# A change to a kernel

A Trainium2 kernel in raw Bass. Each change is traced through the code before it is run; then its result is given, and at the end why.

## The inputs

The reference program's inputs, by name, type and shape:

~~~text
L0_attn_x: float32 [16, 256, 128]
L0_attn_WQ_w: float32 [128, 128]
L0_attn_WQ_b: float32 [128]
L0_attn_WK_w: float32 [128, 128]
L0_attn_WK_b: float32 [128]
L0_attn_WV_w: float32 [128, 128]
L0_attn_WV_b: float32 [128]
L0_attn_Wo_w: float32 [128, 128]
L0_attn_Wo_b: float32 [128]
L0_ffn_router_w: float32 [8, 128]
L0_ffn_w_fc: float32 [8, 128, 512]
L0_ffn_b_fc: float32 [8, 512]
L0_ffn_w_proj: float32 [8, 512, 128]
L0_ffn_b_proj: float32 [8, 128]
L0_c: float32 [16, 128]
L0_wmod: float32 [128, 768]
~~~

## The kernel

This version passes the check below. Parts that the changes do not touch are left out, as marked.

~~~python
from contextlib import ExitStack
import numpy as np
import concourse.bass as bass
from concourse import mybir
F32 = mybir.dt.float32
F32R = mybir.dt.float32r
BF16 = mybir.dt.bfloat16
U32 = mybir.dt.uint32
I32 = mybir.dt.int32
ALU = mybir.AluOpType
ACT = mybir.ActivationFunctionType
AX = mybir.AxisListType.X
B, T, D = 16, 256, 128
HEADS, DK = 16, 8
P = 128
TILES = T // P
GROUPS = HEADS // 4
ROWS = 32
PARTS = 3 * DK
EXPERTS, HID = 8, 512
HC = HID // P
NTILES = B * TILES
EPS = 1e-5
SCALE = float(DK) ** -0.5
MASKED = -1.0e30
FIRST, LAST = 4, 14
assert (LAST - FIRST) % 2 == 0
GROUP_B = (LAST - 2, B - (LAST - 2))
GROUP_TILES = [n * TILES for n in GROUP_B]
GROUP_FROM = [0, GROUP_TILES[0]]
ROW_TILES = [2 * n + EXPERTS - 1 for n in GROUP_TILES]
ROW_FROM = [0, ROW_TILES[0]]
ALL_ROW_TILES = sum(ROW_TILES)
RING = 6
ROUNDS = ALL_ROW_TILES // RING
assert ALL_ROW_TILES % RING == 0
FIRST_ROUNDS = (ROW_TILES[0] - 1) // RING
ROW = D + 2
SKIPPED = 1 << 20
ROUTE_LEN = EXPERTS + EXPERTS * EXPERTS + NTILES + ALL_ROW_TILES
RANKS_AT = 64
ROUTE_STEPS = 16
STAGE = HID + HC + D
class Step:
    def __init__(self, t, i=None, u=0):
        self.t, self.i, self.u = t, i, u
    def has(self, d):
        return 0 <= self.t + d < B
    def value(self, d, per, n):
        first = (self.t + d) * per + n
        if self.i is None:
            return first
        return self.i * (2 * per) + first
    def wait(self, eng, sem, d, per, n):
        if self.t + d >= 0:
            eng.wait_ge(sem, self.value(d, per, n))
    def slot_wait(self, eng, sems, d):
        b = self.t + d
        n = 16 * (b // 2 + 1)
        eng.wait_ge(sems[b % 2], n if self.i is None else self.i * 16 + n)
    def hold(self, eng, sem, d, per, n, passed):
        if self.t + d >= 0:
            eng.wait_ge(sem, self.value(d, per, n))
            if self.i is not None:
                eng.sem_inc(passed, 1)
    def pick(self, ap, axis, d):
        b = self.t + d
        if self.i is None:
            index = [slice(None)] * len(ap.shape)
            index[axis] = b
            return ap[tuple(index)]
        names = [f"x{n}" for n in range(len(ap.shape))]
        left = " ".join("(tt uu)" if n == axis else x for n, x in enumerate(names))
        right = " ".join("tt uu" if n == axis else x for n, x in enumerate(names))
        v = ap.rearrange(f"{left} -> {right}", uu=2)
        index = [slice(None)] * len(v.shape)
        index[axis] = bass.ds(self.i + b // 2, 1)
        index[axis + 1] = b % 2
        v = v[tuple(index)]
        names = [f"y{n}" for n in range(len(v.shape))]
        new = names[:axis] + [f"(y{axis} y{axis + 1})"] + names[axis + 2:]
        return v.rearrange(f"{' '.join(names)} -> {' '.join(new)}")
def steps(eng, emit):
    for t in range(-1, FIRST):
        emit(Step(t))
    with eng.Fori(0, (LAST - FIRST) // 2) as i:
        for u in range(2):
            emit(Step(FIRST + u, i, u))
    for t in range(LAST, B + 2):
        emit(Step(t))
USES = {
    -1: [("qm0", -1), ("qm1", -1)], 1: [("heads0", -2)], 2: [("heads1", -2)], 3: [("k0", 0), ("q0", 0)],
    4: [("k1", 0)], 5: [("q1", 0), ("attnT", -2)], 6: [("zT", 1)], 7: [("wo", -2)],
    8: [("qkv0", 1)], 9: [("qkv1", 1)], 11: [("z2T", -2)], 13: [("router", -2)],
}
MISC = [use for slot in sorted(USES) for use in USES[slot]]
MAX_AT = {5: (0, 1), 6: (2, 3), 7: (4, 5), 8: (6, 7), 9: (8, 9), 10: (10, 11), 11: (12, 13), 12: (14, 15)}
BANK = {name: n % 2 for n, (name, _) in enumerate(MISC)}
def before(name, s):
    at = [n for n, (x, _) in enumerate(MISC) if x == name][0]
    bank = at % 2
    for back in range(0, 3):
        for n in range(len(MISC) - 1, -1, -1):
            if n % 2 != bank or (back == 0 and n >= at):
                continue
            x, d = MISC[n]
            if 0 <= s.t - back + d < B:
                return x, d - back
    return None
def block_program(nc, x, c_t, wmod, wqkv, bqkv, wo, bo, router, w_fc, b_fc, w_proj, b_proj,
                  cos, sin, ident, causal, route, places, blank, out):
    with ExitStack() as ctx:
        def sb(name, shape, dt=F32):
            return ctx.enter_context(nc.sbuf_tensor(name, shape, dt))
        def psum(name):
            return ctx.enter_context(nc.psum_tensor(name, [P, 512], F32))
        def sem(name):
            return ctx.enter_context(nc.semaphore(name))
        def parted(name, shapes):
            sizes = [int(np.prod(shape)) for shape in shapes]
            whole = sb(name, [P, sum(sizes)])
            parts, at = [], 0
            for shape, size in zip(shapes, sizes):
                dims = [f"x{n}" for n in range(len(shape))]
                kw = {d: v for d, v in zip(dims[1:], shape[1:])}
                parts.append(whole[:, at:at + size].rearrange(f"p ({' '.join(dims)}) -> p {' '.join(dims)}", **kw))
                at += size
            return whole, parts
# ... lines 129 to 172 left out
        maxima = sb("maxima", [P, TILES, HEADS])
# ... lines 174 to 176 left out
        heads_t = [heads_ts[:, n] for n in range(2)]
# ... lines 178 to 187 left out
        rows = sb("rows", [P, NTILES, ROW])
# ... lines 189 to 213 left out
        def over_of(t, size):
            flat = t[:].rearrange("p " + " ".join(f"x{n}" for n in range(len(t.shape) - 1)) + " -> p ("
                                  + " ".join(f"x{n}" for n in range(len(t.shape) - 1)) + ")")
            return flat[:, 0:size]
        wmod_s = over_of(heads_ts, 6 * D)
        staged_all = over_of(v_wides, 3 * STAGE).rearrange("p (n c) -> p n c", n=3)
        staged = [staged_all[:, n] for n in range(3)]
        act_all = over_of(early_b, 2 * HID).rearrange("p (n c t) -> p n c t", n=2, c=HC)
        act = [act_all[:, n] for n in range(2)]
        small = over_of(probs, RING * ROW + RING * D + 4 * D)
        row_in_all = small[:, 0:RING * ROW].rearrange("p (n r) -> p n r", n=RING)
        row_in = [row_in_all[:, n] for n in range(RING)]
        y_out_all = small[:, RING * ROW:RING * (ROW + D)].rearrange("p (n d) -> p n d", n=RING)
        y_out = [y_out_all[:, n] for n in range(RING)]
        row_t_all = small[:, RING * (ROW + D):RING * (ROW + D) + 2 * P].rearrange("p (n d) -> p n d", n=2)
        row_t = [row_t_all[:, n] for n in range(2)]
        y_biased = [small[:, RING * (ROW + D) + (2 + n) * P:RING * (ROW + D) + (3 + n) * P] for n in range(2)]
        y_pair = [over_of(t, 8 * T).rearrange("p (b a k d) -> p b a k d", b=4, a=TILES, k=2)
                  for t in (heads_ts, early_a)]
        sums = over_of(early_c, 4 * T).rearrange("p (n a d) -> p n a d", n=4, a=TILES)
        y_sum = [sums[:, n] for n in range(2)]
        y_gated = [sums[:, 2 + n] for n in range(2)]
        misc = [psum(f"misc{n}") for n in range(2)]
        ps_max = [psum(f"ps_max{n}") for n in range(2)]
        ps_sc = [psum(f"ps_sc{n}") for n in range(2)]
        ps_pv = [psum(f"ps_pv{n}") for n in range(2)]
        gate_dram = nc.dram_tensor("gate_rows", [B, 4 * D], F32).ap()
        sorted_dram = nc.dram_tensor("sorted_rows", [ALL_ROW_TILES * P, ROW], F32).ap()
        result_dram = nc.dram_tensor("results", [B * T * 2, D], F32).ap()
        names = """loaded_a loaded_b loaded_c loaded_o loaded_w gate_out gate_in zeroed
        masks_ready c_exp_done c_den_done c_sig_done silu_done mod_mm gate_mm mod_done sign_done neg_done size_done gate_done
        stats_done moments_done eps_done rstd_done z_done zt_done ht_done qkv_mm qkv_done
        rope_done roped_done q_high k_high q_low k_low k_tr q_tr k_stacked q_stacked v_done
        max_mm max_done shift_high shifts_done qm_tr qm_stacked score_mm exp_done pv_mm heads_done
        heads_tr rsum_done attn_done attn_tr attn_t_done wo_mm wo_bias wo_gated x1_done x1_kept dve_passed pool_passed
        stats2_done moments2_done eps2_done rstd2_done z2_done z2_tr h2_done router_mm logits_done
        row_scaled rows_done blank_out top_done at_done gap_done gap_exp_done route_step shared
        chosen_done rank_mm ranks_read slots_done sorted_a sorted_b expert_done
        x_turned row_t_done staged_done up_mm gelu_done down_mm y_biased y_done
        y_summed y_gated final_done written sp_passed tails_done""".split()
        S = {n: sem(n) for n in names}
# ... lines 255 to 277 left out
        def expert_at(i, u):
            v = expert_of[:].rearrange("o (i u) -> o i u", u=RING)
            return v[:, bass.ds(i + u // RING, 1), u % RING]
        def halves(v, m):
            return v.rearrange("p a (g f i) -> p a g f i", f=2, i=4)[:, :, :, m, :]
# ... lines 283 to 326 left out
            def load_row(i, u):
                if not isinstance(i, int):
                    sp.wait_ge(y_sent[u], i * 16)
                    sp.sem_inc(S["sp_passed"], 1)
                elif i > 0:
                    sp.wait_ge(y_sent[u], 16 * i)
                sp.dma_start(row_in[u], sorted_v[:, bass.ds(i, 1), u, :].rearrange("p i r -> p (i r)")
                             ).then_inc(row_loaded[u], 16)
            def load_pairs(n):
                if n >= 2:
                    sp.wait_ge(S["y_summed"], 4 * (n - 1))
                for b in range(4):
                    sp.dma_start(y_pair[n % 2][:, b].rearrange("p a k d -> p a (k d)"), pair_v[:, 4 * n + b]
                                 ).then_inc(pairs_in[n], 16)
            def store(n):
                sp.wait_ge(S["final_done"], 4 * (n + 1))
                sp.dma_start(out_v[:, 4 * n:4 * n + 4].rearrange("p b a d -> p (b a) d"),
                             x1[:, 4 * n:4 * n + 4].rearrange("p b a d -> p (b a) d")).then_inc(S["written"], 16)
# ... lines 345 to 373 left out
        def _(pool):
# ... lines 375 to 385 left out
            def tails(group, k):
                js = slice(GROUP_FROM[group], GROUP_FROM[group] + GROUP_TILES[group])
                nc.gpsimd.tensor_copy(rows[:, js, D:D + 1].rearrange("p n o -> p (n o)"), share[:, k, js]).then_inc(S["tails_done"], 1)
                nc.gpsimd.tensor_copy(rows[:, js, D + 1:D + 2].bitcast(U32).rearrange("p n o -> p (n o)"),
                                      places_s[:, k, js]).then_inc(S["tails_done"], 1)
                pool.wait_ge(S["tails_done"], 4 * group + 2 * k + 2)
            def sort_rows(group, k, tiles, signal):
                for n in tiles:
                    nc.gpsimd.indirect_dma_start(
                        sorted_dram, bass.IndirectOffsetOnAxis(ap=slots[:, k, n:n + 1], axis=0),
                        rows[:, n, :], None).then_inc(S[signal], 16)
            def emit(s):
                if s.t == LAST + 1:
# ... lines 399 to 428 left out
                if s.has(-2):
# ... lines 430 to 439 left out
                    nc.gpsimd.tensor_tensor(s.pick(rows_v, 1, -2)[:, :, 0:D], row_scaled[:],
                                            m[:, 3 * D:4 * D].rearrange("p (o d) -> p o d", o=1).broadcast_to(wide),
                                            ALU.add).then_inc(S["rows_done"], 1)
                if s.has(1):
                    s.hold(pool, S["qkv_done"], 1, 2, 2, S["pool_passed"])
# ... lines 445 to 459 left out
            def send(i, u):
                pool.wait_ge(S["y_done"], i * RING + (u + 1))
                if not isinstance(i, int):
                    pool.sem_inc(S["pool_passed"], 1)
                nc.gpsimd.indirect_dma_start(
                    result_dram, bass.IndirectOffsetOnAxis(ap=row_in[u][:, D + 1:D + 2].bitcast(U32), axis=0),
                    y_out[u], None, bounds_check=B * T * 2 - 1, oob_is_err=False).then_inc(y_sent[u], 16)
# ... lines 467 to 478 left out
        def _(act_e):
            act_e.wait_ge(S["loaded_a"], 32)
            nc.scalar.activation(c_exp[:], c_s[:], ACT.Exp, scale=-1.0).then_inc(S["c_exp_done"], 1)
            def gap_exponential(group):
                js = slice(GROUP_FROM[group], GROUP_FROM[group] + GROUP_TILES[group])
                act_e.wait_ge(S["gap_done"], group + 1)
                nc.scalar.activation(gap_exp[:, js], gap[:, js], ACT.Exp).then_inc(S["gap_exp_done"], 1)
            def emit(s):
                def high_parts(n):
                    s.wait(act_e, S["roped_done"], 0, 1, 1)
                    if s.t == 0:
                        act_e.wait_ge(S["zeroed"], 8)
                    which, parts, slots, name, old = (
                        (1, k_parts, (0, 2), "k_high", "k_tr"), (0, q_parts, (0, 1), "q_high", "qm_tr"))[n]
                    s.wait(act_e, S[old], -1, 2, 2)
                    src = roped.rearrange("p a (w h d) -> p a w h d", w=2, h=HEADS)[:, :, which]
                    for slot in slots:
                        nc.scalar.activation(parts[:, :, :, slot * DK:(slot + 1) * DK], src,
                                             ACT.Copy).then_inc(S[name], 1)
                def exp(h):
                    s.wait(act_e, S["score_mm"], -1, 16, h + 1)
                    if h >= 8:
                        s.wait(act_e, S["pv_mm"], -1, 4, h // 4 - 1)
                    else:
                        s.wait(act_e, S["pv_mm"], -2, 4, h // 4 + 3)
                    nc.scalar.activation(probs[:, h % 8, :], ps_sc[h % 2][:, 0:384], ACT.Exp,
                                         scale=SCALE).then_inc(S["exp_done"], 1)
                def heads_out(g, d):
                    s.wait(act_e, S["pv_mm"], d, 4, g + 1)
                    s.wait(act_e, S["heads_tr"], d - 2, 2, 2)
                    nc.scalar.activation(heads_t[(s.t + d) % 2][:, g, :], ps_pv[g % 2][:, 0:T],
                                         ACT.Copy).then_inc(S["heads_done"], 1)
                def take_out(name):
                    bank = misc[BANK[name]]
                    if name[:2] == "qm":
                        n = int(name[2])
                        s.wait(act_e, S["qm_tr"], -1, 2, n + 1)
                        s.wait(act_e, S["score_mm"], -2, 16, 16)
                        nc.scalar.activation(qm_stack[:, 2 * n:2 * n + 2, :].rearrange("p g t -> p (g t)"),
                                             bank[:], ACT.Copy).then_inc(S["qm_stacked"], 1)
                    elif name in ("k0", "k1", "q0", "q1"):
                        which, n = name[0], int(name[1])
                        s.wait(act_e, S[f"{which}_tr"], 0, 2, n + 1)
                        dst = k_stack[s.t % 2] if which == "k" else q_stack
                        if which == "k":
                            s.wait(act_e, S["score_mm"], -2, 16, 16)
                        else:
                            s.wait(act_e, S["max_mm"], -1, 16, 16)
                        nc.scalar.activation(dst[:, 2 * n:2 * n + 2, :].rearrange("p g t -> p (g t)"),
                                             bank[:], ACT.Copy).then_inc(S[f"{which}_stacked"], 1)
                    elif name == "attnT":
                        s.wait(act_e, S["attn_tr"], -2, 1, 1)
                        s.wait(act_e, S["wo_mm"], -3, 1, 1)
                        nc.scalar.activation(attn_t[:], bank[:, 0:T], ACT.Copy).then_inc(S["attn_t_done"], 1)
                    elif name == "zT":
                        s.wait(act_e, S["zt_done"], 1, 1, 1)
                        s.wait(act_e, S["qkv_mm"], 0, 2, 2)
                        if s.t == -1:
                            act_e.wait_ge(S["mod_done"], 4)
                        m = s.pick(mod[:], 1, 1)
                        nc.scalar.activation(h_t[:], bank[:, 0:T], ACT.Identity,
                                             bias=m[:, 0:1], scale=m[:, 1:2]).then_inc(S["ht_done"], 1)
                    elif name == "z2T":
                        s.wait(act_e, S["z2_tr"], -2, 1, 1)
                        s.wait(act_e, S["router_mm"], -3, 1, 1)
                        m = s.pick(mod[:], 1, -2)
                        nc.scalar.activation(h2_now, bank[:, 0:T], ACT.Identity,
                                             bias=m[:, 2:3], scale=m[:, 3:4]).then_inc(S["h2_done"], 1)
# ... lines 547 to 562 left out
            def gelu(i, u):
                act_e.wait_ge(S["up_mm"], i * RING + (u + 1))
                act_e.wait_ge(S["down_mm"], i * RING + (u + 1))
                for hc in range(HC):
                    nc.scalar.activation(act[u % 2][:, hc, :], ps_sc[u % 2][:, hc * P:(hc + 1) * P], ACT.Gelu_apprx_tanh,
                                         bias=staged[u % 3][:, HID + hc:HID + hc + 1]).then_inc(S["gelu_done"], 1)
            act_e.wait_ge(S["x1_done"], B)
            act_e.wait_ge(S["roped_done"], B)
# ... lines 571 to 576 left out
        def _(dve):
# ... lines 578 to 596 left out
            nc.vector.tensor_scalar(gate_sign[:], g, 0.0, 2.0, ALU.is_ge, ALU.mult).then_inc(S["sign_done"], 1)
            nc.vector.tensor_scalar(gate_neg[:], g, -1.0, 0.25, ALU.mult, ALU.max).then_inc(S["neg_done"], 1)
            dve.wait_ge(S["neg_done"], 1)
            nc.vector.tensor_tensor(gate_size[:], g, gate_neg[:], ALU.max).then_inc(S["size_done"], 1)
            dve.wait_ge(S["sign_done"], 1)
            dve.wait_ge(S["size_done"], 1)
            nc.vector.tensor_scalar_add(gate_row[:, 2 * D:3 * D], ps_max[1][0:B, 2 * D:3 * D], 1.0).then_inc(S["gate_done"], 1)
            nc.vector.tensor_copy(gate_row[:, 3 * D:4 * D], ps_max[1][0:B, 3 * D:4 * D]).then_inc(S["gate_done"], 1)
            nc.vector.scalar_tensor_tensor(out=gate_row[:, 0:2 * D], in0=gate_sign[:], scalar=-1.0, in1=gate_size[:],
                                           op0=ALU.add, op1=ALU.mult).then_inc(S["gate_done"], 1)
            def statistics(s, d, src, st, mo, sd, md):
                for a in range(TILES):
                    nc.vector.bn_stats(st[:, a, :], src[:, a, :]).then_inc(S[sd], 1)
                s.hold(dve, S[sd], d, 2, 2, S["dve_passed"])
                for a in range(TILES):
                    nc.vector.bn_aggr(mo[:, a, :], st[:, a, :]).then_inc(S[md], 1)
            def normalise(s, d, src, mo, rs, zz, rd, zd, readers):
                s.wait(dve, S[rd], d, 1, 1)
                s.wait(dve, S[readers], d - 1, 1, 1)
                if readers == "z2_tr":
                    s.wait(dve, S["row_scaled"], d - 1, 1, 1)
                for a in range(TILES):
                    nc.vector.tensor_scalar(zz[:, a, :], src[:, a, :], mo[:, a, 0:1], rs[:, a:a + 1],
                                            ALU.subtract, ALU.mult).then_inc(S[zd], 1)
            def find_top(tiles):
                lg = logits[:].rearrange("p b (a e) -> p (b a) e", a=TILES)
                for n in tiles:
                    nc.vector.max(top[:, n, :], lg[:, n, :]).then_inc(S["top_done"], 1)
                dve.wait_ge(S["top_done"], tiles[-1] + 1)
                for n in tiles:
                    nc.vector.max_index(top_at[:, n, :], top[:, n, :], lg[:, n, :]).then_inc(S["at_done"], 1)
            def choose(group):
# ... lines 629 to 638 left out
                to = slice(js.start + group, js.stop + group)
                nc.vector.tensor_tensor(chosen[:, to], hot[:, 0, js], hot[:, 1, js], ALU.add).then_inc(S["chosen_done"], 1)
            def read_ranks(group, bank):
                dve.wait_ge(S["rank_mm"], group + 1)
                n = (GROUP_TILES[group] + 1) * EXPERTS
                to = slice(GROUP_FROM[group] + group, GROUP_FROM[group] + group + GROUP_TILES[group] + 1)
                nc.vector.tensor_copy(ranks[:, to].rearrange("p n e -> p (n e)"), bank[:, RANKS_AT:RANKS_AT + n]
                                      ).then_inc(S["ranks_read"], 1)
            def place(group):
# ... lines 648 to 660 left out
                nc.vector.reciprocal(first, gap_den[:, js]).then_inc(S["shared"], 1)
                nc.vector.tensor_reduce(tiles_of[:], over[:, :, 0:nt], AX, ALU.add).then_inc(S["route_step"], 1)
                dve.wait_ge(S["shared"], 2 * group + 1)
                nc.vector.tensor_tensor(share[:, 1, js], first, gap_exp[:, js],
# ... lines 665 to 670 left out
                dve.wait_ge(S["route_step"], done + 4)
                nc.vector.tensor_reduce(base_0[:], ahead[:], AX, ALU.add).then_inc(S["route_step"], 1)
                dve.wait_ge(S["route_step"], done + 5)
                nc.vector.tensor_scalar_add(base[:], base_0[:], float(ROW_FROM[group])).then_inc(S["route_step"], 1)
# ... lines 675 to 683 left out
                for k in range(2):
                    nc.vector.tensor_reduce(slot_f[:, k, js], slot_hot[:, k, js], AX, ALU.add).then_inc(S["route_step"], 1)
                dve.wait_ge(S["route_step"], done + 11)
                nc.vector.tensor_copy(slots[:, :, js], slot_f[:, :, js]).then_inc(S["slots_done"], 1)
# ... lines 688 to 692 left out
                dve.wait_ge(S["route_step"], done + 12)
                nc.vector.tensor_reduce(reached_n[:, ts], reached[:, 0:ROW_TILES[group]], AX, ALU.add).then_inc(S["route_step"], 1)
                dve.wait_ge(S["route_step"], done + 13)
                nc.vector.tensor_scalar_add(expert_of[:, ts], reached_n[:, ts], -1.0).then_inc(S["expert_done"], 1)
            def emit(s):
                def rope_sum():
                    s.wait(dve, S["rope_done"], 0, 5, 5)
                    s.wait(dve, S["q_high"], -1, 2, 2)
                    nc.vector.tensor_tensor(roped, rope_a, rope_b, ALU.add).then_inc(S["roped_done"], 1)
                def low_parts(n):
                    which, parts, of, to, high, low = (
                        (1, k_parts, 0, 1, "k_high", "k_low"), (0, q_parts, 0, 2, "q_high", "q_low"))[n]
                    s.wait(dve, S[high], 0, 2, 2)
                    src = roped.rearrange("p a (w h d) -> p a w h d", w=2, h=HEADS)[:, :, which]
                    nc.vector.tensor_tensor(parts[:, :, :, to * DK:(to + 1) * DK], src,
                                            parts[:, :, :, of * DK:(of + 1) * DK].bitcast(F32),
                                            ALU.subtract).then_inc(S[low], 1)
                def divide(a):
                    s.wait(dve, S["heads_tr"], -2, 2, a + 1)
                    m = misc[BANK[f"heads{a}"]][:].rearrange("p (h r) -> p h r", h=HEADS)
                    nc.vector.reciprocal(rsum[:, a, :], m[:, :, DK]).then_inc(S["rsum_done"], 1)
                    s.wait(dve, S["rsum_done"], -2, 2, a + 1)
                    s.wait(dve, S["attn_tr"], -3, 1, 1)
                    nc.vector.tensor_tensor(attn[:, a], m[:, :, 0:DK],
                                            rsum[:, a, :].rearrange("p (h o) -> p h o", o=1).broadcast_to([P, HEADS, DK]),
                                            ALU.mult).then_inc(S["attn_done"], 1)
                def residual():
                    s.wait(dve, S["wo_mm"], -2, 1, 1)
                    if s.t == 2:
                        dve.wait_ge(S["loaded_o"], 48)
                        dve.wait_ge(S["gate_in"], 16)
                    bias = bo_s[:].rearrange("p (o d) -> p o d", o=1).broadcast_to([P, TILES, D])
                    gate = s.pick(gates[:], 1, -2)[:, 0:D].rearrange("p (o d) -> p o d", o=1).broadcast_to([P, TILES, D])
                    nc.vector.tensor_tensor(proj_b, misc[BANK["wo"]][:, 0:T].rearrange("p (a d) -> p a d", a=TILES),
                                            bias, ALU.add).then_inc(S["wo_bias"], 1)
                    s.wait(dve, S["wo_bias"], -2, 1, 1)
                    nc.vector.tensor_tensor(proj_g, proj_b, gate, ALU.mult).then_inc(S["wo_gated"], 1)
                    s.wait(dve, S["wo_gated"], -2, 1, 1)
                    s.slot_wait(dve, xres_loaded, -2)
                    s.wait(dve, S["x1_kept"], -3, 1, 1)
                    nc.vector.tensor_tensor(x1_now, proj_g, x_res[s.t % 2][:], ALU.add).then_inc(S["x1_done"], 1)
                    s.wait(dve, S["x1_done"], -2, 1, 1)
                def maxima_of(h):
                    s.wait(dve, S["max_mm"], 0, 16, h + 1)
                    nc.vector.tensor_reduce(maxima[:, 0, h:h + 1], ps_max[h % 2][:, 0:128], AX, ALU.max)
                    nc.vector.tensor_reduce(maxima[:, 1, h:h + 1], ps_max[h % 2][:, 128:384], AX,
                                            ALU.max).then_inc(S["max_done"], 1)
                if s.has(0):
                    rope_sum()
                if s.has(1):
                    s.slot_wait(dve, x_loaded, 1)
                    statistics(s, 1, x_in[(s.t + 1) % 2], stats, moments, "stats_done", "moments_done")
                if s.has(0):
                    low_parts(0)
                if s.has(-2):
                    divide(0)
                if s.has(0):
                    low_parts(1)
                if s.has(-2):
                    divide(1)
                if s.has(1):
                    normalise(s, 1, x_in[(s.t + 1) % 2], moments, rstd, z, "rstd_done", "z_done", "zt_done")
                for h in range(HEADS):
                    if s.has(0):
                        for m in MAX_AT.get(h, ()):
                            maxima_of(m)
                    if h == 7 and s.has(-2):
                        residual()
                        statistics(s, -2, x1_now, stats2, moments2, "stats2_done", "moments2_done")
                    if h in (8, 9) and s.has(1):
                        a = h - 8
                        s.wait(dve, S["qkv_mm"], 1, 2, a + 1)
                        s.wait(dve, S["rope_done"], 0, 5, 5)
                        s.wait(dve, S["v_done"], 0, 1, 1)
                        nc.vector.tensor_tensor(qkv[:, a, :], misc[BANK[f"qkv{a}"]][:, 0:384], bqkv_s[:],
                                                ALU.add).then_inc(S["qkv_done"], 1)
                    if h == 10 and s.has(-2):
                        normalise(s, -2, x1_now, moments2, rstd2, z2, "rstd2_done", "z2_done", "z2_tr")
                    if s.t == LAST and h < 8:
                        if h == 0:
                            dve.wait_ge(S["loaded_w"], 48)
                            dve.wait_ge(S["logits_done"], GROUP_B[0])
                        find_top(range(3 * h, 3 * h + 3))
                    if s.t == LAST and h == 8:
                        choose(0)
                if s.has(0):
                    s.wait(dve, S["max_done"], 0, 16, 16)
                    m = maxima[:].rearrange("p a (h o) -> p (a h) o", o=1)
                    v = q_parts[:].rearrange("p a h r -> p (a h) r")
                    nc.vector.tensor_scalar(v[:, :, PARTS:PARTS + 1], m, -1.0, None, ALU.mult).then_inc(S["shift_high"], 1)
                    s.wait(dve, S["shift_high"], 0, 1, 1)
                    nc.vector.scalar_tensor_tensor(out=v[:, :, PARTS + 1:PARTS + 2], in0=m, scalar=-1.0,
                                                   in1=v[:, :, PARTS:PARTS + 1].bitcast(F32),
                                                   op0=ALU.mult, op1=ALU.subtract).then_inc(S["shifts_done"], 1)
                if s.has(-2):
                    s.wait(dve, S["router_mm"], -2, 1, 1)
                    if s.t == LAST:
# ... lines 790 to 802 left out
            choose(1)
            read_ranks(1, ps_max[0])
            place(1)
            dve.wait_ge(S["expert_done"], 2)
            dve.wait_ge(S["loaded_c"], 64)
            def stage(i, u):
                e = dve.value_load(expert_at(i, u), min_val=0, max_val=EXPERTS - 1)
                if not (isinstance(i, int) and i * RING + u < 3):
                    dve.wait_ge(S["gelu_done"], i * (RING * HC) + (u - 2) * HC)
                nc.vector.tensor_copy(staged[u % 3], wfc_s[:, bass.ds(e, 1), :].rearrange("p o c -> p (o c)")
                                      ).then_inc(S["staged_done"], 1)
            def turned_out(i, u):
                dve.wait_ge(S["x_turned"], i * RING + (u + 1))
                if not (isinstance(i, int) and i * RING + u < 2):
                    dve.wait_ge(S["up_mm"], i * RING + (u - 1))
                nc.vector.tensor_copy(row_t[u % 2], misc[u % 2][:, 0:P]).then_inc(S["row_t_done"], 1)
            def weighted(i, u):
                dve.wait_ge(S["down_mm"], i * RING + (u + 3))
                if not (isinstance(i, int) and i * RING + u < 2):
                    dve.wait_ge(S["y_done"], i * RING + (u - 1))
                nc.vector.tensor_tensor(y_biased[u % 2], ps_pv[u % 2][:, 0:D], staged[u % 3][:, HID + HC:], ALU.add
                                        ).then_inc(S["y_biased"], 1)
                dve.wait_ge(S["y_biased"], i * RING + (u + 1))
                if not (isinstance(i, int) and i == 0):
                    dve.wait_ge(y_sent[u], i * 16)
                nc.vector.tensor_scalar(y_out[u], y_biased[u % 2], row_in[u][:, D:D + 1], None, ALU.mult).then_inc(S["y_done"], 1)
            def final(b):
                n = b // 4
                if b % 4 == 0:
                    dve.wait_ge(pairs_in[n], 64)
                yp = y_pair[n % 2][:, b % 4]
                nc.vector.tensor_tensor(y_sum[b % 2], yp[:, :, 0, :], yp[:, :, 1, :], ALU.add).then_inc(S["y_summed"], 1)
                dve.wait_ge(S["y_summed"], b + 1)
                gate = gates[:, b, D:2 * D].rearrange("p (o d) -> p o d", o=1).broadcast_to([P, TILES, D])
                nc.vector.tensor_tensor(y_gated[b % 2], y_sum[b % 2], gate, ALU.mult).then_inc(S["y_gated"], 1)
                dve.wait_ge(S["y_gated"], b + 1)
                nc.vector.tensor_tensor(x1[:, b], y_gated[b % 2], x1[:, b], ALU.add).then_inc(S["final_done"], 1)
            def tile(i, u):
                if not (isinstance(i, int) and i * RING + u + 2 >= ALL_ROW_TILES):
                    stage(i, u + 2)
                    turned_out(i, u + 2)
                weighted(i, u)
# ... lines 845 to 860 left out
        def _(pe):
            def take(name, s):
                prev = before(name, s)
                if prev:
                    who, d = prev
                    sem_name, per, k = freed[who]
                    s.wait(pe, S[sem_name], d, per, k)
                return misc[BANK[name]]
            def rank(group, bank):
                pe.wait_ge(S["chosen_done"], group + 1)
                nt = GROUP_TILES[group]
                at = GROUP_FROM[group] + group
                nc.tensor.matmul(bank[:, RANKS_AT:RANKS_AT + (nt + 1) * EXPERTS], strict[:],
                                 chosen[:, at:at + nt + 1].rearrange("p n e -> p (n e)"),
                                 start=True, stop=False, skip_group_check=True)
                for n in range(nt):
                    later = nt - n
                    last = nc.tensor.matmul(
                        bank[:, RANKS_AT + (n + 1) * EXPERTS:RANKS_AT + (nt + 1) * EXPERTS].rearrange("p (n e) -> p n e", e=EXPERTS),
                        ones[:], chosen[:, at + n:at + n + 1, :].broadcast_to([P, later, EXPERTS]),
                        start=False, stop=(n == nt - 1), skip_group_check=True)
                last.then_inc(S["rank_mm"], 1)
            pe.wait_ge(S["silu_done"], 1)
            for n, j in enumerate((0, 1, 3, 4)):
                last = nc.tensor.matmul(ps_max[0][:, n * B:(n + 1) * B], wmod_s[:, j * D:(j + 1) * D], c_silu[:],
                                        start=True, stop=True)
            last.then_inc(S["mod_mm"], 1)
            for n, j in enumerate((2, 5, 4, 3)):
                last = nc.tensor.matmul(ps_max[1][0:B, n * D:(n + 1) * D], c_silu[:], wmod_s[:, j * D:(j + 1) * D],
                                        start=True, stop=True)
            last.then_inc(S["gate_mm"], 1)
            pe.wait_ge(S["masks_ready"], 7)
            pe.wait_ge(S["zeroed"], 8)
            def emit(s):
                def spread(which, n, parts, sem_name, d):
                    bank = take(f"{which}{n}", s)
                    for g in range(2):
                        for a in range(TILES):
                            src = parts[:, a, 4 * (2 * n + g):4 * (2 * n + g) + 4, :].rearrange("p h r -> p (h r)").bitcast(F32)
                            last = nc.tensor.transpose(bank[:, g * T + a * P:g * T + (a + 1) * P], src, ident_s[:])
                    last.then_inc(S[sem_name], 1)
                def scores_for_max(h):
                    if h >= 2:
                        s.wait(pe, S["max_done"], 0, 16, h - 1)
                    else:
                        s.wait(pe, S["max_done"], -1, 16, 15 + h)
                    if s.t == 0 and h == 0:
                        pe.wait_ge(S["mod_done"], 4)
                        pe.wait_ge(S["size_done"], 1)
                        pe.wait_ge(S["gate_done"], 3)
                    if h % 8 == 0:
                        s.wait(pe, S["k_stacked"], 0, 2, h // 8 + 1)
                        s.wait(pe, S["q_stacked"], 0, 2, h // 8 + 1)
                    g = h // 4
                    rows = slice(ROWS * (h % 4), ROWS * (h % 4) + PARTS)
                    ks = k_stack[s.t % 2][rows, g, :]
                    bank = ps_max[h % 2]
                    blocks = bank[:].rearrange("p (c k) -> p c k", k=P)
                    nc.tensor.matmul(blocks[:, 0:4:3, :], q_stack[rows, g, 0:P], ks.rearrange("p (c k) -> p c k", k=P),
                                     start=True, stop=False, skip_group_check=True)
                    nc.tensor.matmul(bank[:, P:3 * P], q_stack[rows, g, P:2 * P], ks,
                                     start=False, stop=False, skip_group_check=True)
                    nc.tensor.matmul(blocks[:, 0:4:2, :], ident_b[:], mask_q[:],
                                     start=False, stop=True, skip_group_check=True).then_inc(S["max_mm"], 1)
                def scores(h):
                    if h % 8 == 0:
                        s.wait(pe, S["qm_stacked"], -1, 2, h // 8 + 1)
                    if h >= 2:
                        s.wait(pe, S["exp_done"], -1, 16, h - 1)
                    else:
                        s.wait(pe, S["exp_done"], -2, 16, 15 + h)
                    g = h // 4
                    r = ROWS * (h % 4)
                    rows = slice(r, r + PARTS + 2)
                    ks = k_stack[(s.t - 1) % 2]
                    bank = ps_sc[h % 2]
                    nc.tensor.matmul(bank[:, 0:T], ks[rows, g, 0:P], qm_stack[rows, g, :],
                                     start=True, stop=False, skip_group_check=True)
                    late = qm_stack[rows, g, P:2 * P].rearrange("p (o q) -> p o q", o=1).broadcast_to([PARTS + 2, 2, P])
                    nc.tensor.matmul(bank[:, T:2 * T].rearrange("p (c k) -> p c k", k=P), ks[rows, g, P:2 * P], late,
                                     start=False, stop=False, skip_group_check=True)
                    nc.tensor.matmul(bank[:].rearrange("p (c k) -> p c k", k=P)[:, 0:4:2, :], ident_b[:], mask_k[:],
                                     start=False, stop=True, skip_group_check=True).then_inc(S["score_mm"], 1)
                def weigh(g, d):
                    s.wait(pe, S["exp_done"], d, 16, 4 * g + 4)
                    if g == 0:
                        s.wait(pe, S["v_done"], d, 1, 1)
                    if g >= 2:
                        s.wait(pe, S["heads_done"], d, 4, g - 1)
                    else:
                        s.wait(pe, S["heads_done"], d - 1, 4, g + 3)
                    vw = v_wide[(s.t + d) % 2]
                    for a in range(TILES):
                        for w in range(4):
                            h = 4 * g + w
                            rows = slice(ROWS * w, ROWS * (w + 1))
                            last = nc.tensor.matmul(
                                ps_pv[g % 2][rows, a * P:T], vw[:, a, h, :],
                                probs[:, h % 8, 0:T] if a == 0 else probs[:, h % 8, T:T + P],
                                start=(a == 0), stop=(a == 1), skip_group_check=True)
                    last.then_inc(S["pv_mm"], 1)
                def fill(name):
                    if name[:2] == "qm":
                        s.wait(pe, S["shifts_done"], -1, 1, 1)
                        spread("qm", int(name[2]), q_parts, "qm_tr", -1)
                        return
                    if name in ("k0", "k1", "q0", "q1"):
                        which = name[0]
                        s.wait(pe, S[f"{which}_low"], 0, 1, 1)
                        spread(which, int(name[1]), k_parts if which == "k" else q_parts, f"{which}_tr", 0)
                        return
                    if name[:5] == "heads":
                        a = int(name[5])
                        s.wait(pe, S["heads_done"], -2, 4, 4)
                        bank = take(name, s)
                        for g in range(GROUPS):
                            last = nc.tensor.transpose(bank[:, g * P:(g + 1) * P],
                                                       heads_t[s.t % 2][:, g, a * P:(a + 1) * P], ident_s[:])
                        last.then_inc(S["heads_tr"], 1)
                    elif name == "attnT":
                        s.wait(pe, S["attn_done"], -2, 2, 2)
                        bank = take(name, s)
                        for a in range(TILES):
                            last = nc.tensor.transpose(bank[:, a * P:(a + 1) * P],
                                                       attn[:, a].rearrange("p h d -> p (h d)"), ident_s[:])
                        last.then_inc(S["attn_tr"], 1)
                    elif name == "zT":
                        s.wait(pe, S["z_done"], 1, 2, 2)
                        bank = take(name, s)
                        for a in range(TILES):
                            last = nc.tensor.transpose(bank[:, a * P:(a + 1) * P], z[:, a, :], ident_s[:])
                        last.then_inc(S["zt_done"], 1)
                    elif name == "wo":
                        s.wait(pe, S["attn_t_done"], -2, 1, 1)
# ... lines 995 to 997 left out
                        for a in range(TILES):
                            last = nc.tensor.matmul(bank[:, a * D:(a + 1) * D], attn_t[:, a * P:(a + 1) * P], wo_s[:],
                                                    start=True, stop=True)
                        last.then_inc(S["wo_mm"], 1)
                    elif name[:3] == "qkv":
                        a = int(name[3])
# ... lines 1004 to 1007 left out
                    elif name == "z2T":
                        s.wait(pe, S["z2_done"], -2, 2, 2)
                        bank = take(name, s)
                        for a in range(TILES):
                            last = nc.tensor.transpose(bank[:, a * P:(a + 1) * P], z2[:, a, :], ident_s[:])
                        last.then_inc(S["z2_tr"], 1)
                    elif name == "router":
                        s.wait(pe, S["h2_done"], -2, 1, 1)
                        bank = take(name, s)
                        for a in range(TILES):
                            last = nc.tensor.matmul(bank[:, a * EXPERTS:(a + 1) * EXPERTS], h2_now[:, a * P:(a + 1) * P],
                                                    router_s[:], start=True, stop=True)
                        last.then_inc(S["router_mm"], 1)
                        if s.t == LAST:
                            rank(0, bank)
                for h in range(-1, HEADS):
# ... lines 1024 to 1027 left out
                    for name, d in USES.get(h, []):
                        if s.has(d):
                            fill(name)
                        if name == "qm0" and s.has(-2):
                            weigh(3, -2)
                    if s.has(0):
                        for m in MAX_AT.get(h, ()):
                            scores_for_max(m)
            steps(pe, emit)
            rank(1, ps_max[0])
            pe.wait_ge(S["loaded_c"], 64)
            pe.wait_ge(S["expert_done"], 2)
            pe.wait_ge(S["exp_done"], B * 16)
            pe.wait_ge(S["heads_done"], B * 4)
            pe.sem_inc(S["down_mm"], 2)
            def turn(i, u):
                n = u // RING + 1
                pe.wait_ge(row_loaded[u % RING], i * 16 + 16 * n)
                if not (isinstance(i, int) and i * RING + u < 2):
                    pe.wait_ge(S["row_t_done"], i * RING + (u - 1))
                nc.tensor.transpose(misc[u % 2][:, 0:P], row_in[u % RING][:, 0:D], ident_s[:]).then_inc(S["x_turned"], 1)
            def up(i, u):
                pe.wait_ge(S["row_t_done"], i * RING + (u + 1))
                pe.wait_ge(S["staged_done"], i * RING + (u + 1))
                if not (isinstance(i, int) and i * RING + u < 2):
                    pe.wait_ge(S["gelu_done"], i * (RING * HC) + (u - 1) * HC)
                for hc in range(HC):
                    last = nc.tensor.matmul(ps_sc[u % 2][:, hc * P:(hc + 1) * P], staged[u % 3][:, hc * P:(hc + 1) * P],
                                            row_t[u % 2], start=True, stop=True)
                last.then_inc(S["up_mm"], 1)
            def down(i, u):
                e = pe.value_load(expert_at(i, u), min_val=0, max_val=EXPERTS - 1)
                if not (isinstance(i, int) and i * RING + u < 2):
                    pe.wait_ge(S["y_biased"], i * RING + (u - 1))
                for hc in range(HC):
                    pe.wait_ge(S["gelu_done"], i * (RING * HC) + (u * HC + hc + 1))
                    last = nc.tensor.matmul(ps_pv[u % 2][:, 0:D], act[u % 2][:, hc, :],
                                            wproj_s[:, bass.ds(e, 1), hc, :].rearrange("p o d -> p (o d)"),
                                            start=(hc == 0), stop=(hc == HC - 1))
                last.then_inc(S["down_mm"], 1)
            def tile(i, u):
                left = ALL_ROW_TILES - (i * RING + u) if isinstance(i, int) else ALL_ROW_TILES
                if left > 1:
                    up(i, u + 1)
                if left > 2:
                    turn(i, u + 2)
                down(i, u)
            turn(0, 0)
            turn(0, 1)
# ... lines 1077 to 1084 left out
def kernel(**inputs):
# ... lines 1086 to 1093 left out
    def table(first, second):
        row = np.concatenate([first, second], 1)
        return np.tile(row, (1, 2 * HEADS)).reshape(TILES, P, 256).transpose(1, 0, 2)
    after = np.triu(np.full((P, P), MASKED, np.float32), 1)
# ... lines 1098 to 1122 left out
    for name, a in arrays.items():
        a = np.ascontiguousarray(a)
        feeds[f"in_{name}"] = a
        args.append(nc.dram_tensor(f"in_{name}", a.shape, mybir.dt.from_np(a.dtype), kind="ExternalInput").ap())
    args.append(nc.dram_tensor("out", (B, T, D), F32, kind="ExternalOutput").ap())
# ... lines 1128 to 1130 left out
~~~

## The check

Each version is built for the chip and then run in the instruction-level simulator with its race detector on. The run must end, and the outputs must be finite and agree with the reference within bounds. A version can fail by a data race, a semaphore race, a deadlock, NaN or inf, wrong values, a read of memory that it has not written, or a refusal by the build. The simulator fills memory that was never written with NaN and refuses most reads of bytes that still belong to an earlier tile. The race detector takes semaphore waits and drains, with what follows from them, as order. Queue order serves between TensorE's matmuls and transposes, except in the row-tile case below; on another engine it does not order a compute instruction's write after an earlier compute instruction's read, whatever the distance. It also counts as data races, when nothing orders them, two engines on one PSUM bank and 32-partition quadrant, reads included; two matmuls from different row tiles of one tiling mode into one bank and quadrant; and two Pool instructions in which different Q7 cores both read or both write the same 16 partitions, the cores being counted from each operand's start partition. A wait on an engine's compute instruction covers its earlier compute instructions. Most reads of SBUF or PSUM bytes last written under another tensor's name are refused, padding included.

## Change 1, to the kernel above

~~~diff
--- before.py
+++ after.py
@@ -94,6 +94,7 @@
     8: [("qkv0", 1)], 9: [("qkv1", 1)], 11: [("z2T", -2)], 13: [("router", -2)],
 }
 MISC = [use for slot in sorted(USES) for use in USES[slot]]
+RESIDUAL_AT, QKV_AT, NORMALISE_AT = 7, (8, 9), 10
 MAX_AT = {5: (0, 1), 6: (2, 3), 7: (4, 5), 8: (6, 7), 9: (8, 9), 10: (10, 11), 11: (12, 13), 12: (14, 15)}
 BANK = {name: n % 2 for n, (name, _) in enumerate(MISC)}
 def before(name, s):
@@ -234,9 +235,10 @@
         y_sum = [sums[:, n] for n in range(2)]
         y_gated = [sums[:, 2 + n] for n in range(2)]
         misc = [psum(f"misc{n}") for n in range(2)]
-        ps_max = [psum(f"ps_max{n}") for n in range(2)]
+        ps_max = [psum(f"ps_max{n}") for n in range(3)]
         ps_sc = [psum(f"ps_sc{n}") for n in range(2)]
-        ps_pv = [psum(f"ps_pv{n}") for n in range(2)]
+        ps_halves = psum("ps_halves")
+        ps_pv = [ps_halves[:, n * T:(n + 1) * T] for n in range(2)]
         gate_dram = nc.dram_tensor("gate_rows", [B, 4 * D], F32).ap()
         sorted_dram = nc.dram_tensor("sorted_rows", [ALL_ROW_TILES * P, ROW], F32).ap()
         result_dram = nc.dram_tensor("results", [B * T * 2, D], F32).ap()
@@ -734,8 +736,8 @@
                     s.wait(dve, S["x1_done"], -2, 1, 1)
                 def maxima_of(h):
                     s.wait(dve, S["max_mm"], 0, 16, h + 1)
-                    nc.vector.tensor_reduce(maxima[:, 0, h:h + 1], ps_max[h % 2][:, 0:128], AX, ALU.max)
-                    nc.vector.tensor_reduce(maxima[:, 1, h:h + 1], ps_max[h % 2][:, 128:384], AX,
+                    nc.vector.tensor_reduce(maxima[:, 0, h:h + 1], ps_max[h % 3][:, 0:128], AX, ALU.max)
+                    nc.vector.tensor_reduce(maxima[:, 1, h:h + 1], ps_max[h % 3][:, 128:384], AX,
                                             ALU.max).then_inc(S["max_done"], 1)
                 if s.has(0):
                     rope_sum()
@@ -756,17 +758,17 @@
                     if s.has(0):
                         for m in MAX_AT.get(h, ()):
                             maxima_of(m)
-                    if h == 7 and s.has(-2):
+                    if h == RESIDUAL_AT and s.has(-2):
                         residual()
                         statistics(s, -2, x1_now, stats2, moments2, "stats2_done", "moments2_done")
-                    if h in (8, 9) and s.has(1):
-                        a = h - 8
+                    if h in QKV_AT and s.has(1):
+                        a = QKV_AT.index(h)
                         s.wait(dve, S["qkv_mm"], 1, 2, a + 1)
                         s.wait(dve, S["rope_done"], 0, 5, 5)
                         s.wait(dve, S["v_done"], 0, 1, 1)
                         nc.vector.tensor_tensor(qkv[:, a, :], misc[BANK[f"qkv{a}"]][:, 0:384], bqkv_s[:],
                                                 ALU.add).then_inc(S["qkv_done"], 1)
-                    if h == 10 and s.has(-2):
+                    if h == NORMALISE_AT and s.has(-2):
                         normalise(s, -2, x1_now, moments2, rstd2, z2, "rstd2_done", "z2_done", "z2_tr")
                     if s.t == LAST and h < 8:
                         if h == 0:
@@ -900,10 +902,10 @@
                             last = nc.tensor.transpose(bank[:, g * T + a * P:g * T + (a + 1) * P], src, ident_s[:])
                     last.then_inc(S[sem_name], 1)
                 def scores_for_max(h):
-                    if h >= 2:
-                        s.wait(pe, S["max_done"], 0, 16, h - 1)
-                    else:
-                        s.wait(pe, S["max_done"], -1, 16, 15 + h)
+                    if h >= 3:
+                        s.wait(pe, S["max_done"], 0, 16, h - 2)
+                    elif h == 0:
+                        s.wait(pe, S["max_done"], -1, 16, 16)
                     if s.t == 0 and h == 0:
                         pe.wait_ge(S["mod_done"], 4)
                         pe.wait_ge(S["size_done"], 1)
@@ -914,7 +916,7 @@
                     g = h // 4
                     rows = slice(ROWS * (h % 4), ROWS * (h % 4) + PARTS)
                     ks = k_stack[s.t % 2][rows, g, :]
-                    bank = ps_max[h % 2]
+                    bank = ps_max[h % 3]
                     blocks = bank[:].rearrange("p (c k) -> p c k", k=P)
                     nc.tensor.matmul(blocks[:, 0:4:3, :], q_stack[rows, g, 0:P], ks.rearrange("p (c k) -> p c k", k=P),
                                      start=True, stop=False, skip_group_check=True)
~~~

### Trace

1. The hunks in order:
- Constants: adds `RESIDUAL_AT, QKV_AT, NORMALISE_AT = 7, (8, 9), 10`.
- PSUM: `ps_max` goes from 2 to 3 tensors. `ps_pv` changes from two tensors to two 256-column views of one tensor, `ps_halves`.
- `maxima_of`: reads `ps_max[h % 3]`.
- DVE emit: the literals 7, 8, 9 and 10 are replaced by the names.
- `scores_for_max` waits: for h >= 3, `max_done` of h - 2 in this step; for h == 0, 16 of the previous step; for h = 1 and 2, nothing.
- `scores_for_max` bank: `ps_max[h % 3]`.

2. Names. `h == RESIDUAL_AT` is h == 7. `h in QKV_AT` is 8 or 9, and `QKV_AT.index(h)` gives 0 or 1, equal to the old `h - 8`. `NORMALISE_AT` is 10. The DVE order is unchanged.

3. PSUM space. Each `psum(name)` is [128, 512] fp32, or 2 KiB, which is one bank. The sum is misc 2 + ps_max 3 + ps_sc 2 + ps_halves 1 = 8 banks. The Trainium skill's PSUM page gives 8 per partition, so it fits exactly. `ps_halves` views are [128, 256]. `ps_pv[g % 2][rows, a * P:T]` stays in 0:256, `ps_pv[g % 2][:, 0:T]` takes all 256, and `[:, 0:D]` takes 128. No printed use runs past a view.

4. The ring of three in `ps_max`. Can PE overwrite a bank before DVE has read it?
- h = 3 goes to bank 0, last used by h = 0. It waits `max_done` >= 16t + 1, which is `maxima_of(0)`. That increment is on the second reduce, and a wait on it covers the first one.
- h = 8 goes to bank 2, last used by h = 5, and waits for 6. h = 15 goes to bank 0, last used by h = 12, and waits for 13.
- Next step, h = 0 waits for all 16 of the previous step. h = 1 and h = 2 follow it on PE, so their old readers (h = 13 and h = 14) are covered too.
In the dynamic loop, `value` adds `self.i * 32` for per = 16, consistent with two steps per trip. This closes by these waits.

5. Can those waits deadlock? `maxima_of(15)` sits at DVE slot 12 of the previous step. PE reaches h = 0 at slot 5 of the next step, so it asks only for earlier work. Within a pair at slot 6, h = 3 needs `maxima_of(0)`, issued at DVE slot 5 and needing only `max_mm` 1. No cycle appears.

6. Other users of the `ps_max` banks. The preamble writes `ps_max[0]` and `ps_max[1]`. At t = 0, h = 0, PE waits `mod_done` 4, `size_done` 1 and `gate_done` 3, before all three heads. `rank(1, ps_max[0])` now follows h = 15 in bank 0 instead of h = 14. It waits `chosen_done` 2, incremented in `choose(1)`, which DVE runs after all its steps, so `maxima_of(15)` is covered. Bank 2 has no printed user besides the heads.

7. Row tiles in `ps_max`. Heads h and h + 3 use different 32-row tiles in one bank. Step 4's wait separates them: head h + 3 starts only after DVE has read h, which itself waited for `max_mm` on h's last matmul. Closed.

8. Accumulation bits in `ps_halves`. `weigh` uses `start=(a == 0)`, which clears the bits of the whole bank in that quadrant, the other half included. Does an open group in the other half lose its bits? All eight matmuls of one g are issued before those of g + 1, so the other half's group is finished, and only bits are cleared, not data. For each w, the a = 0 start precedes its a = 1 continuation in the same quadrant, and starts for other w lie in other quadrants. In `down`, the four hc matmuls are likewise contiguous. Values survive.

9. Bank sharing in attention. PE's `weigh(g)` and ACT's `heads_out(g - 1)` now touch one bank in all four quadrants. `weigh(g)` waits `heads_done` g - 1, which is `heads_out(g - 2)`, so the direct wait does not cover g - 1. It also waits `exp_done` 4g + 4, which would cover `heads_out(g - 1)` if ACT issues it before `exp(4g + 3)`. That calling order is in the part of ACT's emit left out, so this place stays undecided.

10. Bank sharing in the expert phase, where the lines are printed. PE writes in `down(i, u)`: `ps_pv[u % 2][:, 0:D]`. DVE reads in `weighted(i, u)`: `nc.vector.tensor_tensor(y_biased[u % 2], ps_pv[u % 2][:, 0:D], ...)`. Take i = 0.
- `down(0)` writes columns 0:128 of `ps_halves` and raises `down_mm` to 3 (PE added 2 beforehand).
- `weighted(0)` waits `down_mm` >= 3 and then reads columns 0:128.
- `down(1)` writes columns 256:384 of the same bank. For u < 2 there is no `y_biased` wait. It waits only `gelu_done` 5 to 8.
Does anything before `down(1)` imply that `weighted(0)`'s read has ended?

11. Indirect edges into `down(1)`. `gelu(1)` waits `up_mm` 2 and `down_mm` 2; neither needs DVE's read. PE's `tile(0, 1)` runs `up(2)` and `turn(3)` first. `up(2)` waits `row_t_done` 3, `staged_done` 3 and `gelu_done` 4. DVE's `tile(0, 0)` issues `stage(2)`, `turned_out(2)`, then `weighted(0)`, so both counts are reached before the read. `turn(3)` waits `row_loaded[3]` 16 and `row_t_done` 2, again earlier. Nothing orders the read before `down(1)`. The reverse order is absent as well: `weighted(0)` asks for `down_mm` 3, while `down(1)` makes it 4.

12. A middle trip. `down(u)` with u = 3 waits `y_biased` i * 6 + 2, which is `weighted(1)`. The read of `weighted(2)` follows `turned_out(4)` on DVE. PE's `up(4)` before `down(3)` covers only `turned_out(4)`. `gelu(3)` waits `down_mm` i * 6 + 4, which with the head start of 2 is `down(1)`. The pair is open again. The same distance of two holds at the last tiles, where `left` removes `up` and `turn` waits and adds none. With separate banks this distance was right; with one bank it leaves adjacent tiles unordered.

13. Is it a conflict when the columns differ? Both accesses span 128 partitions, so all four quadrants of the bank. The Trainium skill's PSUM page says a TensorE write and a VectorE read in one bank and quadrant collide even at disjoint columns, and that guarding must be by bank and quadrant. The check counts such a pair as a data race.

14. Weighing. The renamed slots, the bank count, the ring of three and the accumulation bits all hold. The pairing in step 9 may race earlier, depending on unseen order, and would be of the same kind. The pairing in steps 10 to 12 is unordered on every schedule: DVE reading `ps_pv[0]` for tile u while PE writes `ps_pv[1]` for tile u + 1, both in `ps_halves`. No deadlock or wrong constant precedes it. The forecast is a data race by PSUM bank conflict.

Verdict before the run: it fails with a data race (chance of passing: 3 in 100).

### Result

The version failed with a data race.

~~~text
PsumBankConflict: PSUM bank conflict (core 0): PE WRITE(ps_halves) and the earlier DVE READ(ps_halves) both use PSUM bank 7, partitions 0-31, and nothing orders them: the earlier instruction is DVE instruction #1081 and engine PE is only synchronized with DVE instructions through #1080.
Prior Instruction I-3217 : DVE TensorTensor wait:S[down_mm]>=3 out=[dt.float32@probs_set+1804:[[3072, 128], [1, 128]]] in=[dt.float32@ps_halves_set:[[512, 128], [1, 128]], dt.float32@v_wides_set+516:[[2048, 128], [1, 128]]] op=AluOpType.add  update:S[y_biased]++1
Current Instruction I-6351 :  PE Matmult out=[dt.float32@ps_halves_set+256:[[512, 128], [1, 128]]] in=[dt.float32@wproj_s_set:R[PE_tmp_6349][[4096, 128], [1, 128]], dt.float32@early_b_set+512:[[1024, 128], [1, 128]]] start_tensor_calc=True stop_tensor_calc=False tile_size=(128, 128) tile_position=(0, 0) 
~~~

## Trying a fix

Steps 10 and 11 found it: DVE #1081, waiting `down_mm` >= 3, is `weighted(0)`; PE's write at `ps_halves_set+256` is `down(1)`, synchronized only through #1080. Adjacent expert tiles need separate banks; `ps_max[1]` and `ps_max[2]` are idle then. `weigh` also needs its `heads_done` distance shortened to one.

~~~diff
--- before.py
+++ after.py
@@ -823,5 +823,5 @@
                 if not (isinstance(i, int) and i * RING + u < 2):
                     dve.wait_ge(S["y_done"], i * RING + (u - 1))
-                nc.vector.tensor_tensor(y_biased[u % 2], ps_pv[u % 2][:, 0:D], staged[u % 3][:, HID + HC:], ALU.add
+                nc.vector.tensor_tensor(y_biased[u % 2], ps_max[1 + u % 2][:, 0:D], staged[u % 3][:, HID + HC:], ALU.add
                                         ).then_inc(S["y_biased"], 1)
                 dve.wait_ge(S["y_biased"], i * RING + (u + 1))
@@ -948,8 +948,8 @@
                     if g == 0:
                         s.wait(pe, S["v_done"], d, 1, 1)
-                    if g >= 2:
-                        s.wait(pe, S["heads_done"], d, 4, g - 1)
+                    if g >= 1:
+                        s.wait(pe, S["heads_done"], d, 4, g)
                     else:
-                        s.wait(pe, S["heads_done"], d - 1, 4, g + 3)
+                        s.wait(pe, S["heads_done"], d - 1, 4, 4)
                     vw = v_wide[(s.t + d) % 2]
                     for a in range(TILES):
@@ -1064,5 +1064,5 @@
                 for hc in range(HC):
                     pe.wait_ge(S["gelu_done"], i * (RING * HC) + (u * HC + hc + 1))
-                    last = nc.tensor.matmul(ps_pv[u % 2][:, 0:D], act[u % 2][:, hc, :],
+                    last = nc.tensor.matmul(ps_max[1 + u % 2][:, 0:D], act[u % 2][:, hc, :],
                                             wproj_s[:, bass.ds(e, 1), hc, :].rearrange("p o d -> p (o d)"),
                                             start=(hc == 0), stop=(hc == HC - 1))
~~~

Two banks make the `y_biased` distance of two right again. `rank(1, ps_max[0])` waits `chosen_done` 2, which covers the last `maxima_of` reads before `down(0)`; the total stays eight banks. The new `heads_done` waits could deadlock only if ACT issued `heads_out(g - 1)` after something needing `weigh(g)`; the run passed attention without a conflict, so that order likely exists already. A later fault in left-out lines remains the main risk. Chance of passing: 90 in 100.

The patched version passed the check.

The run confirms that the expert pair no longer conflicts: `weighted(u)` and `down(u + 1)` remain unordered, but they now use different banks. The patched version was not run on a chip. It cures the fault, keeping the ring of three, the halves in attention and the overlap of `down(u + 1)` with `weighted(u)`. "Adjacent expert tiles need separate banks" is too strong: a `y_biased` wait at distance one would also order them. "`weigh` also needs" is unproven: no run had the other hunks without it.

## Why change 1 failed

The deciding rule, in the check and on the Trainium skill's PSUM page, is that two engines must be ordered per bank and 32-partition quadrant, whatever the columns. Before the change, adjacent tiles used separate banks, so reuse of a bank came two tiles later, where the `y_biased` wait at `u - 1` orders it.

A chip is exposed too: the page measured TensorE-write against VectorE-read collisions at disjoint columns, with error 1004 and wrong reads. This kernel on a chip is not run.

The trace in hindsight. Steps 10 to 12 decided it and hold.

Step 9 rested on left-out ACT lines and stayed open. The failing run reported only the expert-phase pair, so the attention pairing was likely ordered there, but the message does not settle it. The patched version does not rest on that order: `s.wait(pe, S["heads_done"], d, 4, g)` covers `heads_out(g - 1)` directly, and at g = 0 the wait asks for all four of the step before.

To carry over. When two PSUM tensors are merged into column halves of one bank, check every writer and reader in all phases that use the alias: a wait at distance two that was enough for alternating banks can leave adjacent uses unordered.
